# A change to a kernel

A Trainium2 kernel in raw Bass. Each change is traced through the code before it is run; then its result is given, and at the end why.

## The inputs

From the reference program:

~~~python
kernel_name = 'mk_adj_resnorm_d2_adj_r2_54c998'
~~~

The reference program's inputs, by name, type and shape:

~~~text
x: float32 [8, 2048, 128]
adj: float32 [8, 2048, 2048]
L0_gnn_W: float32 [128, 128]
L0_gnn_a: float32 [128, 1]
L0_gnn_ln_g: float32 [128]
L0_gnn_ln_b: float32 [128]
L0_gnn_W1: float32 [128, 128]
L0_gnn_b1: float32 [128]
L0_gnn_W2: float32 [128, 128]
L0_gnn_b2: float32 [128]
L0_gnn_W3: float32 [128, 128]
L0_gnn_b3: float32 [128]
L1_gnn_W_proj: float32 [128, 128]
L1_gnn_a_w: float32 [1, 65]
L1_gnn_bias: float32 [128]
~~~

## The kernel

This version passes the check below. Parts that the changes do not touch are left out, as marked.

~~~python
import concourse.bass as bass
from concourse import mybir
from contextlib import ExitStack
def build_program(nc, x, adj, W, a, ln_g, ln_b, W1, b1, W2, b2, W3, b3, W_proj, a_w, bias, out):
    fp32 = mybir.dt.float32
    bf16 = mybir.dt.bfloat16
    ALU = mybir.AluOpType
    ACT = mybir.ActivationFunctionType
    AX_X = mybir.AxisListType.X
    B, N, D = x.shape
    P = 128
    DH = (a_w.shape[1] - 1) // 2
    H = D // DH
    K = 64
    GT = 4
    GROUP = GT * P
    NB = N // GROUP
    NG = B * NB
    JT = N // P
    HA = DH + 1
    HR = D + 2 * H
    CHUNK = 4
    NC_ = JT // CHUNK
    EPS = 1e-5
    PAD = 1.0000001111620804e-05
    BIG = 2.0 ** 100
    TINY = 1e-30
    LAG = 3
    HP = H - 1
    x1_d = nc.dram_tensor("x1_scratch", [NG, P, GT * D], fp32).ap()
    h_d = nc.dram_tensor("h_scratch", [NG, P, GT * HR], fp32).ap()
    rho_d = nc.dram_tensor("rho_scratch", [B, H * JT, P], fp32).ap()
    x_g = x.rearrange("b (g t p) f -> (b g) p t f", p=P, t=GT)
    out_g = out.rearrange("b (g t p) f -> (b g) p t f", p=P, t=GT)
    h_b = h_d.rearrange("(b g) p c -> b p g c", g=NB)
    rho_b = rho_d.rearrange("b (h g t) i -> b g h (t i)", h=H, g=NB)
    adj_g = adj.rearrange("b (g t p) j -> (b g) p t j", p=P, t=GT)
    ctx = ExitStack()
    with ctx:
        def sb(name, shape, dt=fp32):
            return ctx.enter_context(nc.sbuf_tensor(name, shape, dt))
        def sem(name):
            return ctx.enter_context(nc.semaphore(name))
        def bc(ap, axis, shape):
            return ap.unsqueeze(axis).broadcast_to(shape)
        ident = sb("ident", [P, P])
        ones = sb("ones", [H, P])
        ones_row = sb("ones_row", [1, GROUP])
        tiny = sb("tiny", [P, 1])
        zero = sb("zero", [P, GT])
        mhalf = sb("mhalf", [P, GT])
        eps_c = sb("eps_c", [P, GT])
        pen_bias = sb("pen_bias", [P, 1])
        sgn_ident = sb("sgn_ident", [P, P], bf16)
        we_raw = sb("we_raw", [P, 1])
        we_s = sb("we_s", [P, 8])
        W_sb = sb("W_sb", [P, D + 1])
        WT = sb("WT", [P, D])
        a_sb = sb("a_sb", [P, 1])
        W1_sb = sb("W1_sb", [P, D])
        W2_sb = sb("W2_sb", [P, D])
        W3_sb = sb("W3_sb", [P, D])
        b1_sb = sb("b1_sb", [P, 1])
# ... lines 64 to 71 left out
        NX = 4
        X = [sb(f"X{r}", [P, H, GROUP]) for r in range(NX)]
        U = range(NB)
        assert NB == NX
        ST = [X[u][:, 0, :] for u in U]
# ... lines 77 to 84 left out
        rmx = [sb(f"rmx{u}", [P, GT]) for u in U]
        rsm = [sb(f"rsm{u}", [P, GT]) for u in U]
        S = [sb(f"S{u}", [P, GT, P]) for u in U]
        st6 = [sb(f"st6{u}", [P, GT, 6]) for u in U]
        mv = [sb(f"mv{u}", [P, GT, 2]) for u in U]
        ve = [sb(f"ve{u}", [P, GT]) for u in U]
        rstd = [sb(f"rstd{u}", [P, GT]) for u in U]
        NG_ = 4
        NE = 4
        NPEN = 4
        adj_sb = [sb(f"adj_sb{c}", [P, GT, CHUNK * P]) for c in range(NC_)]
        pen = [sb(f"pen{r}", [P, GT, P], bf16) for r in range(NPEN)]
        E = [sb(f"E{r}", [P, GROUP]) for r in range(NE)]
        G = [sb(f"G{r}", [P, GROUP]) for r in range(NG_)]
        RHO = sb("RHO", [P, 2, H, GROUP])
        hb = sb("hb", [P, JT, HR])
        lam = sb("lam", [P, JT, H])
        rho_n = sb("rho_n", [P, H * JT])
        rho_T = sb("rho_T", [H * JT, P])
        rm = sb("rm", [P, H])
        R4 = sb("R4", [H, 1])
        diagR = sb("diagR", [H, H])
        Rb = sb("Rb", [P, H])
        sig = sb("sig", [P, JT, H])
        s_next = sb("s_next", [P, JT, H])
        s_j = sb("s_j", [P, JT, H])
        v_j = sb("v_j", [P, JT, H])
        haug = sb("haug", [P, JT, H, HA])
# ... lines 113 to 131 left out
        psum = ctx.enter_context(nc.psum_tensor("psum", [P, 8, GROUP], fp32))
        bank = [psum[:, i, :] for i in range(8)]
        BA = bank[0:4]
        BB = bank[4:8]
        TA = bank[0:4]
        NT = len(TA)
        LB = bank[4:6]
        ACC = bank[6:8]
# ... lines 140 to 142 left out
        prep_dve = sem("prep_dve")
# ... lines 144 to 178 left out
        adj_in = [sem(f"adj_in{c}") for c in range(NC_)]
# ... lines 180 to 183 left out
        B_pool = sem("B_pool")
        B_dve = sem("B_dve")
        X_sb = sem("X_sb")
# ... lines 187 to 193 left out
        nat_sb = sem("nat_sb")
# ... lines 195 to 209 left out
        res_sb = sem("res_sb")
        x1_in = sem("x1_in")
        xbias_sb = sem("xbias_sb")
        evar = sem("evar")
        erstd_sb = sem("erstd_sb")
        o_done = sem("o_done")
        out_st = sem("out_st")
        dve_b = sem("dve_b")
        dve_e = sem("dve_e")
        pool_turn = sem("pool_turn")
        pool_e = sem("pool_e")
        N_WEIGHTS = 13 + 2 * H
        N_CONST = 15
        POOL0, DVE0, DVE_B, DVE_E, POOL_E = 12, 20, 3, 4, 3
        def chain(eng, semaphore, base):
            count = [0]
            def link(ins):
                count[0] += 1
                ins.then_inc(semaphore, 1)
                eng.wait_ge(semaphore, base + count[0])
            return link, count
        HEAD = 8
        def walk(eng, prepare, tile, epilogue):
            def step(b, g, ib, crossing):
                for k in range(HEAD, JT):
                    if crossing:
                        prepare(b + 1, k)
                    tile(b, g, ib, k, crossing)
                for k in range(HEAD):
                    tile(b + 1 if crossing else b, g + 1, 0 if crossing else ib + 1, k, crossing)
                    epilogue(g, k)
# ... lines 241 to 252 left out
            for k in range(HEAD):
                epilogue(NG - 1, k)
        def walk0(eng, first, middle, last, head=lambda: None):
            first(0)
            head()
            with eng.Fori(0, B - 1) as b:
                middle(b)
                first(b + 1)
                last(b)
            middle(B - 1)
            last(B - 1)
        def is_last(g):
            return isinstance(g, int) and g == NG - 1
        block = ctx.enter_context(nc.Block())
        @block.sync
        def _(sp):
            for dst, src in ((W_sb[:, 0:D], W), (a_sb[:], a), (W1_sb[:], W1), (W2_sb[:], W2), (W3_sb[:], W3),
                             (b1_sb[:], b1.unsqueeze(1)), (b2_sb[:], b2.unsqueeze(1)), (b3_row[:], b3.unsqueeze(0)),
                             (g_bc[:], ln_g.partition_broadcast(P)), (b_bc[:], ln_b.partition_broadcast(P)),
                             (bias_bc[:], bias.partition_broadcast(P)), (Wp_sb[:], W_proj),
                             (we_raw[:], a_w[0, 2 * DH:2 * DH + 1].partition_broadcast(P))):
                sp.dma_start(dst, src).then_inc(weights_in, 16)
# ... lines 275 to 287 left out
            with sp.Fori(0, B) as b:
                for u in U:
                    sp.wait_ge(xb_sb[u], b + 1)
                    sp.wait_ge(xT_ps[u], b + 1)
                    sp.wait_ge(scores_sb[u], b + 1)
                    sp.dma_start(xg[u], x_g[b * NB + u]).then_inc(x_in[u], 16)
                    for q in range(2):
                        at = b * (N * N) + (u * GROUP + q * K) * (N + 1)
# ... lines 296 to 298 left out
            def load_adj(g, c):
                sp.dma_start(adj_sb[c][:], adj_g[g][:, :, c * CHUNK * P:(c + 1) * CHUNK * P]).then_inc(adj_in[c], 16)
            LOAD_AT = (HEAD, HEAD + 1, HEAD + 4, HEAD + 6)
            def load_batch(b):
                sp.dma_start(hb[:].rearrange("p (g t) c -> p g (t c)", g=NB), h_b[b]).then_inc(hb_in, 16)
            for c in range(NC_):
                load_adj(0, c)
            for u in U:
                sp.wait_ge(stored[u], 2 * 16 * B + 1)
            sp.dma_start(x1b[:], x1_d[0]).then_inc(x1_in, 16)
            def load_rho(b, ib):
                sp.dma_start(RHO[:, ib % 2], rho_b[b][ib].partition_broadcast(P)).then_inc(rho_in, 16)
            def prepare(b, k):
                if k == HEAD:
                    if not (isinstance(b, int) and b == 0):
                        sp.wait_ge(haug_sb, 2 * NC_ * b)
                        sp.wait_ge(hsum_ps, b)
                        sp.wait_ge(lam_sb, b)
                    load_batch(b)
                if k == JT - 2:
                    sp.wait_ge(rho_sb, b + 1)
                    sp.dma_start(rho_d[b], rho_T[:]).then_inc(rho_st, 16)
                    sp.wait_ge(rho_st, 16 * (b + 1))
                    load_rho(b, 0)
            def tile(b, g, ib, k, crossing):
                if k in LOAD_AT and not is_last(g):
                    c = LOAD_AT.index(k)
                    sp.wait_ge(adjT_ps, JT * g + CHUNK * (c + 1))
                    load_adj(g + 1, c)
                if k == HEAD + 2 and not crossing and not is_last(g):
                    if not (isinstance(g, int) and g == 0):
                        sp.wait_ge(B_pool, JT * g + 1)
                        sp.wait_ge(B_dve, JT * g + 1)
                    load_rho(b, ib + 1)
            def epilogue(g, k):
                if k == HEAD - 1:
                    sp.wait_ge(o_done, GT * (g + 1))
                    sp.dma_start(out_g[g], o_sb[:]).then_inc(out_st, 16)
                    if not is_last(g):
                        sp.dma_start(x1b[:], x1_d[g + 1]).then_inc(x1_in, 16)
            walk(sp, prepare, tile, epilogue)
            sp.wait_ge(out_st, 16 * NG + 1)
        @block.gpsimd
        def _(pool):
            nc.gpsimd.memset(wlr[:], 0.0).then_inc(const_set, 1)
            nc.gpsimd.memset(ident[:], 0.0).then_inc(const_set, 1)
            nc.gpsimd.memset(ones[:], 1.0).then_inc(const_set, 1)
            nc.gpsimd.memset(ones_row[:], 1.0).then_inc(const_set, 1)
            nc.gpsimd.memset(tiny[:], TINY).then_inc(const_set, 1)
            nc.gpsimd.memset(mhalf[:], -0.5).then_inc(const_set, 1)
            nc.gpsimd.memset(zero[:], 0.0).then_inc(const_set, 1)
            nc.gpsimd.memset(eps_c[:], EPS).then_inc(const_set, 1)
            nc.gpsimd.memset(hmean[:], N * TINY).then_inc(const_set, 1)
            nc.gpsimd.memset(accU[:], 0.0).then_inc(const_set, 1)
            for u in U:
                nc.gpsimd.memset(S[u][:], 0.0).then_inc(const_set, 1)
            pool.wait_ge(const_set, N_CONST - 1)
            nc.gpsimd.affine_select(out=ident[:], in_=ident[:], compare_op=ALU.not_equal, fill=1.0, base=0,
                                    pattern=[[-1, P]], channel_multiplier=1).then_inc(const_set, 1)
            pool.wait_ge(weights_in, 16 * N_WEIGHTS)
            with pool.Fori(0, B) as b:
                link, steps = chain(pool, pool0, b * POOL0)
                for u in U:
                    pool.wait_ge(x_in[u], 3 * 16 * (b + 1))
                    pool.wait_ge(r_sb[u], b + 1)
                    nc.gpsimd.tensor_tensor(xb[u], xg[u], bc(b_bc[:], 1, [P, GT, D]), ALU.add).then_inc(xb_sb[u], 1)
                def z_rstd(u):
                    pool.wait_ge(var_z, GT * (NB * b + u + 1))
                    link(nc.gpsimd.tensor_tensor(ve[u][:], mv[u][:, :, 1], eps_c[:], ALU.add))
                    nc.gpsimd.tensor_tensor(rstd[u][:], ve[u][:], mhalf[:], ALU.pow).then_inc(rstd_z, 1)
                def residual(u):
                    pool.wait_ge(zn_sb[u], GT * (b + 1) + 1)
                    link(nc.gpsimd.tensor_tensor(zn[u], zn[u], bc(g_bc[:], 1, [P, GT, D]), ALU.mult))
                    nc.gpsimd.tensor_tensor(zn[u], zn[u], xb[u], ALU.add).then_inc(r_sb[u], 1)
                def r_rstd(u):
                    pool.wait_ge(var_r, GT * (NB * b + u + 1))
                    link(nc.gpsimd.tensor_tensor(ve[u][:], mv[u][:, :, 1], eps_c[:], ALU.add))
                    nc.gpsimd.tensor_tensor(rstd[u][:], ve[u][:], mhalf[:], ALU.pow).then_inc(rstd_r, 1)
                z_rstd(0)
                z_rstd(1)
# ... lines 379 to 389 left out
            def prepare(b, k):
                pass
            def tile(b, g, ib, k, crossing):
                m = JT * g + k
                if k == 0:
                    pool.wait_ge(rho_in, 16 * (g + 1))
                if not (isinstance(g, int) and g == 0 and k < NX):
                    pool.wait_ge(pv_done, m - NX + 1)
                pool.wait_ge(E_sb, m + 1)
                pool.sem_inc(pool_turn, 1)
                nc.gpsimd.tensor_tensor(X[k % NX][:, 0:HP, :], RHO[:, ib % 2, 0:HP, :],
                                        bc(E[k % NE][:], 1, [P, HP, GROUP]), ALU.mult).then_inc(B_pool, 1)
            def epilogue(g, k):
                link, steps = chain(pool, pool_e, g * POOL_E)
                if k == 2:
                    pool.wait_ge(x1_in, 16 * (g + 1))
                    nc.gpsimd.tensor_tensor(xbias[:], x1b[:], bc(bias_bc[:], 1, [P, GT, D]),
                                            ALU.add).then_inc(xbias_sb, 1)
                if k == 5:
                    pool.wait_ge(evar, GT * (g + 1))
                    link(nc.gpsimd.tensor_tensor(eve[:], emv[:, :, 1], eps_c[:], ALU.add))
                    link(nc.gpsimd.tensor_tensor(erstd[:], eve[:], mhalf[:], ALU.pow))
                    link(nc.gpsimd.tensor_tensor(eprod[:], emv[:, :, 0], erstd[:], ALU.mult))
                    nc.gpsimd.tensor_tensor(eshift[:], zero[:], eprod[:], ALU.subtract).then_inc(shift_sb, 1)
            walk(pool, prepare, tile, epilogue)
        @block.scalar
        def _(act):
            def copy(dst, src):
                return nc.scalar.activation(dst, src, ACT.Copy)
# ... lines 419 to 426 left out
            def first(b):
                for u in U:
                    act.wait_ge(xT_ps[u], b + 2)
                    act.wait_ge(z_ps[u], b + 1)
                    copy(act_T[u], BA[u]).then_inc(xT_sb, 1)
                for u in U:
                    act.wait_ge(wh_ps, NB * b + u + 1)
                    for half, bk in ((1, BA), (0, BB)):
                        copy(whe[u][:, 2 * half:2 * half + 2, :],
                             bk[u][:, 0:2 * (D + 1)].rearrange("p (t c) -> p t c", t=2)).then_inc(wh_sb, 1)
            def exp_blocks(b, u):
                act.wait_ge(scores_sb[u], b + 2)
                nc.scalar.activation(ex[u][:], ex[u][:], ACT.Exp).then_inc(exp_sb, 1)
            def middle(b):
                n = [NB * b + u + 1 for u in U]
                for u in U:
                    act.wait_ge(ST_ps, n[u])
                    copy(ST[u], BB[u]).then_inc(ST_sb, 1)
                for u in U:
                    act.wait_ge(oT_ps, n[u])
                    copy(act_T[u], BA[u]).then_inc(oT_sb, 1)
                for u in U:
                    act.wait_ge(y1_ps, n[u])
                    act.wait_ge(stored[u], 2 * 16 * b + 1)
                    nc.scalar.activation(yb[u], BB[u], ACT.Identity, bias=b1_sb[:]).then_inc(y1_b, 1)
                for u in U:
                    act.wait_ge(y2_ps, n[u])
                    nc.scalar.activation(yb[u], BA[u], ACT.Identity, bias=b2_sb[:]).then_inc(y2_b, 1)
            def last(b):
                n = [NB * b + u + 1 for u in U]
                for u in U:
                    act.wait_ge(x1_sb[u], GT * (b + 1))
                    act.dma_start(x1_d[NB * b + u], yb[u]).then_inc(stored[u], 16)
                    act.wait_ge(x1T_ps, n[u])
                    copy(x1T[u], BA[u]).then_inc(x1T_sb, 1)
                for u in U:
                    if not isinstance(b, int):
                        exp_blocks(b + 1, u)
                    act.wait_ge(h_ps, n[u])
                    for half, bk in ((0, BB), (1, BA)):
                        copy(h_o[u][:, 2 * half:2 * half + 2, :],
                             bk[u][:, 0:2 * HR].rearrange("p (t c) -> p t c", t=2)).then_inc(h_sb[u], 1)
                for u in U:
                    act.wait_ge(h_sb[u], 2 * b + 3)
                    act.dma_start(h_d[NB * b + u], h_o[u].rearrange("p t c -> p (t c)")).then_inc(stored[u], 16)
            def head():
                for u in U:
                    exp_blocks(0, u)
            walk0(act, first, middle, last, head)
            act.wait_ge(prep_dve, 10)
            def penalty(g, k):
                c = k // CHUNK
                act.wait_ge(adj_in[c], 16 * (g + 1))
                if not (isinstance(g, int) and g == 0 and k < NPEN):
                    act.wait_ge(adjT_ps, JT * g + k - NPEN + 1)
                nc.scalar.activation(pen[k % NPEN][:], adj_sb[c][:, :, (k % CHUNK) * P:(k % CHUNK + 1) * P],
                                     ACT.Relu, scale=-BIG, bias=pen_bias[:]).then_inc(pen_sb, 1)
            for k in range(NPEN):
                penalty(0, k)
            def prepare(b, k):
                if k == HEAD + 5:
                    act.wait_ge(lam_sb, b + 1)
                    nc.scalar.activation(rho_n[:].rearrange("p (h t) -> p h t", h=H), lam[:].rearrange("p t h -> p h t"),
                                         ACT.Exp, scale=-0.8).then_inc(rho_n_sb, 1)
                    if not (isinstance(b, int) and b == 0):
                        act.wait_ge(s_sb, b)
                        act.wait_ge(haug_sb, 2 * NC_ * b)
                    act.wait_ge(sig_sb, b + 1)
                    nc.scalar.activation(s_next[:], sig[:], ACT.Exp, scale=0.8).then_inc(sv_sb, 1)
                    nc.scalar.activation(v_j[:], sig[:], ACT.Exp, scale=0.2).then_inc(sv_sb, 1)
                if k == HEAD + 6:
                    act.wait_ge(rho_ps, b + 1)
                    if not (isinstance(b, int) and b == 0):
                        act.wait_ge(rho_st, 16 * b)
                    copy(rho_T[:], LB[0][0:H * JT, 0:P]).then_inc(rho_sb, 1)
                if k == HEAD + 7:
                    act.wait_ge(hsum_ps, b + 1)
                    nc.scalar.activation(hmean[:, :, 0:DH], LB[1][0:1, 0:D].rearrange("p (h d) -> p h d", h=H),
                                         ACT.Copy).then_inc(hmean_sb, 1)
            def tile(b, g, ib, k, crossing):
                m = JT * g + k
                if crossing and 3 <= k < 3 + NC_:
                    if k == 3:
                        act.wait_ge(hv_sb, b + 1)
                    q = slice((k - 3) * CHUNK, (k - 2) * CHUNK)
                    copy(haug[:, q, :, 0:DH], hb[:, q, 0:D].rearrange("p t (h d) -> p t h d", h=H)).then_inc(haug_sb, 1)
                    copy(haug[:, q, :, DH], v_j[:, q]).then_inc(haug_sb, 1)
                act.wait_ge(adjT_ps, m + 1)
                if not (isinstance(g, int) and g == 0 and k < NE):
                    act.wait_ge(B_pool, m - NE + 1)
                    act.wait_ge(B_dve, m - NE + 1)
                nc.scalar.activation(E[k % NE][:], TA[k % NT], ACT.Exp, scale=we_s[:, 3:4],
                                     bias=we_s[:, 5:6]).then_inc(E_sb, 1)
                if not (isinstance(g, int) and g == 0 and k < NG_):
                    act.wait_ge(X_sb, m - NG_ + 1)
                nc.scalar.activation(G[k % NG_][:], TA[k % NT], ACT.Exp, scale=we_s[:, 2:3],
                                     bias=we_s[:, 4:5]).then_inc(G_sb, 1)
                if k + NPEN < JT:
                    penalty(g, k + NPEN)
                elif not is_last(g):
                    penalty(g + 1, k + NPEN - JT)
            def epilogue(g, k):
                if k == 2:
                    act.wait_ge(pv_done, JT * (g + 1))
                    for a_ in range(2):
                        rows = slice(64 * a_, 64 * a_ + HA)
                        copy(accU[rows], psum[rows, 6:8, :]).then_inc(accU_sb, 1)
                if k == 4:
                    act.wait_ge(res_sb, 2 * g + 1)
                    for r in range(2):
                        act.wait_ge(nat_ps, 2 * g + r + 1)
                        copy(natO[:, r].rearrange("p t f -> p (t f)"), LB[r]).then_inc(nat_sb, 1)
                if k == 7:
                    act.wait_ge(shift_sb, g + 1)
                    act.wait_ge(out_st, 16 * g + 1)
                    for t in range(GT):
                        nc.scalar.activation(o_sb[:, t, :], lky[:, t, :], ACT.Identity, scale=erstd[:, t:t + 1],
                                             bias=eshift[:, t:t + 1]).then_inc(o_done, 1)
            walk(act, prepare, tile, epilogue)
        @block.vector
        def _(dve):
            V = nc.vector
            dve.wait_ge(weights_in, 16 * N_WEIGHTS)
            dve.wait_ge(const_set, N_CONST)
            link, _ = chain(dve, prep_dve, 0)
            w = [we_s[:, i:i + 1] for i in range(8)]
            link(V.tensor_scalar(w[0], we_raw[:], 0.0, 2.0, ALU.is_ge, ALU.mult))
            link(V.tensor_scalar(w[0], w[0], -1.0, None, ALU.add))
            link(V.tensor_scalar(w[1], we_raw[:], w[0], 1e-10, ALU.mult, ALU.max))
            link(V.tensor_scalar(w[2], w[1], w[0], None, ALU.mult))
            link(V.tensor_scalar(w[7], w[2], 0.0, None, ALU.max))
            link(V.tensor_scalar(w[3], w[2], 0.2, None, ALU.mult))
            link(V.tensor_scalar(w[4], w[7], -1.0, None, ALU.mult))
            link(V.tensor_scalar(w[5], w[7], -0.2, None, ALU.mult))
            link(V.tensor_scalar(sgn_ident[:], ident[:], w[0], -1.0, ALU.mult, ALU.mult))
            link(V.memset(pen_bias[:], BIG * PAD))
            def normalise(link, src, stats, mean_var, done):
                for t in range(GT):
                    V.bn_stats(stats[:, t, :], src(t))
                dve.drain()
                for t in range(GT):
                    V.bn_aggr(mean_var[:, t, :], stats[:, t, :]).then_inc(done, 1)
            with dve.Fori(0, B) as b:
                link, steps = chain(dve, dve0, b * DVE0)
                n = [NB * b + u + 1 for u in U]
                for u in U:
                    dve.wait_ge(wh_sb, 2 * n[u])
# ... lines 574 to 580 left out
                for u in U:
# ... lines 582 to 584 left out
                    for q in range(2):
                        rows = slice(q * K, (q + 1) * K)
                        V.tensor_tensor(S[u][rows, :, rows], ex[u][rows],
                                        bc(rsm[u][rows], 2, [K, GT, K]), ALU.mult).then_inc(soft_sb, 1)
                for u in U:
                    dve.wait_ge(y1_b, n[u])
                    V.scalar_tensor_tensor(act_T[u], yb[u], 0.01, yb[u], ALU.mult, ALU.max).then_inc(y1_sb, 1)
                for u in U:
                    dve.wait_ge(y2_b, n[u])
                    V.scalar_tensor_tensor(act_T[u], yb[u], 0.01, yb[u], ALU.mult, ALU.max).then_inc(y2_sb, 1)
                def z_stats(u):
                    dve.wait_ge(z_ps[u], b + 2)
                    normalise(link, lambda t: BB[u][:, t * D:(t + 1) * D], st6[u], mv[u], var_z)
                def z_norm(u):
                    dve.wait_ge(rstd_z, n[u])
                    for t in range(GT):
                        V.tensor_scalar(zn[u][:, t, :], BB[u][:, t * D:(t + 1) * D], mv[u][:, t, 0:1],
                                        rstd[u][:, t:t + 1], ALU.subtract, ALU.mult).then_inc(zn_sb[u], 1)
                def r_stats(u):
                    dve.wait_ge(r_sb[u], b + 2)
                    normalise(link, lambda t: zn[u][:, t, :], st6[u], mv[u], var_r)
                def r_norm(u):
                    dve.wait_ge(rstd_r, n[u])
                    for t in range(GT):
                        V.tensor_scalar(zn[u][:, t, :], zn[u][:, t, :], mv[u][:, t, 0:1],
                                        rstd[u][:, t:t + 1], ALU.subtract, ALU.mult).then_inc(x1_sb[u], 1)
                z_stats(0)
                z_stats(1)
# ... lines 613 to 627 left out
            def prepare(b, k):
                link, steps = chain(dve, dve_b, b * DVE_B)
                if k == HEAD + 1:
                    dve.wait_ge(hb_in, 16 * (b + 1))
                    V.reduce_max(rm[:], hb[:, :, D:D + H].rearrange("p t h -> p h t"), AX_X).then_inc(rm_sb, 1)
                if k == HEAD + 2:
                    dve.wait_ge(rmT_ps, b + 1)
                    link(V.reduce_max(R4[:], LB[0][0:H, 0:P], AX_X))
                    V.tensor_scalar(diagR[:], ident[0:H, 0:H], R4[:], None, ALU.mult).then_inc(diag_sb, 1)
                if k == HEAD + 3:
                    steps[0] = 1
                    dve.wait_ge(Rb_ps, b + 1)
                    link(V.tensor_copy(Rb[:], LB[0][:, 0:H]))
                    link(V.tensor_tensor(lam[:], hb[:, :, D + H:HR], bc(Rb[:], 1, [P, JT, H]), ALU.add))
                    V.tensor_scalar(lam[:], lam[:], we_s[:, 7:8], -100.0, ALU.add, ALU.max).then_inc(lam_sb, 1)
                    V.tensor_tensor(sig[:], hb[:, :, D:D + H], bc(Rb[:], 1, [P, JT, H]),
                                    ALU.subtract).then_inc(sig_sb, 1)
                if k == HEAD + 6:
                    dve.wait_ge(hsum_ps, b + 1)
                    dve.wait_ge(sv_sb, 2 * (b + 1))
                    h_rows = hb[:, :, 0:D].rearrange("p t (h d) -> p t h d", h=H)
                    V.tensor_tensor(h_rows, h_rows, bc(v_j[:], 3, [P, JT, H, DH]), ALU.mult).then_inc(hv_sb, 1)
            def tile(b, g, ib, k, crossing):
                m = JT * g + k
                slot = X[k % NX]
                if k == 0:
                    dve.wait_ge(rho_in, 16 * (g + 1))
                    if crossing:
                        dve.wait_ge(sv_sb, 2 * (b + 1))
                        if not (isinstance(g, int) and g == 0):
                            dve.wait_ge(X_sb, m)
                        V.tensor_copy(s_j[:], s_next[:]).then_inc(s_sb, 1)
                        dve.wait_ge(s_sb, b + 1)
                if not (isinstance(g, int) and g == 0 and k < NX):
                    dve.wait_ge(pv_done, m - NX + 1)
                dve.wait_ge(E_sb, m + 1)
                V.tensor_tensor(slot[:, HP, :], RHO[:, ib % 2, HP, :], E[k % NE][:], ALU.mult).then_inc(B_dve, 1)
                dve.wait_ge(G_sb, m + 1)
                dve.wait_ge(B_pool, m + 1)
                for h in range(H):
                    if h == HP:
                        dve.wait_ge(B_dve, m + 1)
                    ins = V.scalar_tensor_tensor(slot[:, h, :], G[k % NG_][:], s_j[:, k, h:h + 1], slot[:, h, :],
                                                 ALU.mult, ALU.max)
                ins.then_inc(X_sb, 1)
            def epilogue(g, k):
                if k == 3:
                    link, steps = chain(dve, dve_e, g * DVE_E)
                    dve.wait_ge(nat_sb, 2 * (g + 1))
                    parts = natO[:].rearrange("p r t (a d) -> p r t a d", a=2)
                    link(V.reciprocal(rden[:], parts[:, :, :, :, DH]))
                    heads = res[:].rearrange("p t (r a d) -> p r t a d", r=2, a=2)
                    for r in range(2):
                        V.tensor_tensor(heads[:, r], parts[:, r, :, :, 0:DH], bc(rden[:, r], 3, [P, GT, 2, DH]),
                                        ALU.mult).then_inc(res_sb, 1)
                    dve.wait_ge(res_sb, 2 * (g + 1) + 1)
                    dve.wait_ge(xbias_sb, g + 1)
                    link(V.tensor_tensor(res[:], res[:], xbias[:], ALU.add))
                    link(V.scalar_tensor_tensor(lky[:], res[:], 0.5, res[:], ALU.mult, ALU.max))
                    link(V.tensor_tensor(lky[:], lky[:], x1b[:], ALU.add))
                    normalise(link, lambda t: lky[:, t, :], est6, emv, evar)
                    assert steps[0] == DVE_E, steps
            walk(dve, prepare, tile, epilogue)
        @block.tensor
        def _(pe):
            T = nc.tensor
            def mm(o, l, r, start=True, stop=True):
                return T.matmul(o, l, r, start=start, stop=stop)
            pe.wait_ge(weights_in, 16 * N_WEIGHTS)
            pe.wait_ge(const_set, N_CONST)
            T.transpose(bank[0][:, 0:D], W_sb[:, 0:D], ident[:]).then_inc(prep_pe, 1)
            T.transpose(bank[1][:, 0:D], Wp_sb[:], ident[:]).then_inc(prep_pe, 1)
            mm(bank[2][:, 0:2 * H], Wp_sb[:], wlr[:]).then_inc(prep_pe, 1)
            pe.wait_ge(prep_act, 1)
            mm(bank[3][:, 0:1], WT[:], a_sb[:]).then_inc(prep_pe, 1)
            pe.wait_ge(prep_act, 4)
            def tsl(t):
                return slice(t * P, (t + 1) * P)
            def first(b):
                for u in U:
                    pe.wait_ge(x_in[u], 3 * 16 * (b + 1))
                    for t in range(GT):
                        ins = T.transpose(BA[u][:, tsl(t)], xg[u][:, t, :], ident[:])
                    ins.then_inc(xT_ps[u], 1)
                for u in U:
                    pe.wait_ge(xT_sb, NB * b + u + 1)
                    for t in (2, 3, 0, 1):
                        if t == 0:
                            pe.wait_ge(zn_sb[u], GT * b + 1)
                        at = (t % 2) * (D + 1)
                        ins = mm((BB, BA)[t // 2][u][:, at:at + D + 1], act_T[u][:, tsl(t)], W_sb[:])
                    ins.then_inc(wh_ps, 1)
            def middle(b):
                n = [NB * b + u + 1 for u in U]
                for u in U:
                    pe.wait_ge(soft_sb, 2 * n[u])
                    pe.wait_ge(h_sb[u], 2 * b + 1)
                    for t in range(GT):
                        ins = T.transpose(BB[u][:, tsl(t)], S[u][:, t, :], ident[:])
                    ins.then_inc(ST_ps, 1)
                for u in U:
                    pe.wait_ge(ST_sb, n[u])
                    for t in range(GT):
                        ins = mm(BA[u][:, tsl(t)], whe[u][:, t, 0:D], ST[u][:, tsl(t)])
                    ins.then_inc(oT_ps, 1)
                for u in U:
                    pe.wait_ge(oT_sb, n[u])
                    mm(BB[u], W1_sb[:], act_T[u]).then_inc(y1_ps, 1)
                for u in U:
                    pe.wait_ge(y1_sb, n[u])
                    mm(BA[u], W2_sb[:], act_T[u]).then_inc(y2_ps, 1)
                for u in U:
                    pe.wait_ge(y2_sb, n[u])
                    for t in range(GT):
                        z = BB[u][:, tsl(t)]
                        mm(z, act_T[u][:, tsl(t)], W3_sb[:], stop=False)
                        mm(z, ST[u][:, tsl(t)], whe[u][:, t, 0:D], start=False, stop=False)
                        ins = mm(z, ones_row[0:1, 0:P], b3_row[:], start=False)
                    ins.then_inc(z_ps[u], 1)
            def last(b):
                n = [NB * b + u + 1 for u in U]
                for u in U:
                    pe.wait_ge(x1_sb[u], GT * (b + 1))
                    if isinstance(b, int):
                        pe.wait_ge(wh_sb, 2 * NB * B)
                    else:
                        pe.wait_ge(wh_sb, 2 * (NB * (b + 1) + u + 1))
                    for t in range(GT):
                        ins = T.transpose(BA[u][:, tsl(t)], zn[u][:, t, :], ident[:])
                    ins.then_inc(x1T_ps, 1)
                for u in U:
                    pe.wait_ge(x1T_sb, n[u])
                    for t in range(GT):
                        at = (t % 2) * HR
                        ins = mm((BB, BA)[t // 2][u][:, at:at + HR], x1T[u][:, tsl(t)], WpT[:])
                    ins.then_inc(h_ps, 1)
            walk0(pe, first, middle, last)
            for u in U:
                pe.wait_ge(h_sb[u], 2 * B + 1)
            pe.wait_ge(prep_dve, 10)
            def transpose_adj(g, k):
                m = JT * g + k
                c = k // CHUNK
                pe.wait_ge(pen_sb, m + 1)
                if not (isinstance(g, int) and g == 0 and k < NT):
                    pe.wait_ge(G_sb, m - NT + 1)
                for t in range(GT):
                    o = TA[k % NT][:, tsl(t)]
                    a0 = (k % CHUNK) * P
                    T.matmul(o, adj_sb[c][:, t, a0:a0 + P], ident[:], is_transpose=True, start=True, stop=False)
                    ins = mm(o, pen[k % NPEN][:, t, :], sgn_ident[:], start=False)
                ins.then_inc(adjT_ps, 1)
            for k in range(LAG):
                transpose_adj(0, k)
            def prepare(b, k):
                if k == HEAD + 1:
                    pe.wait_ge(rm_sb, b + 1)
                    T.transpose(LB[0][0:H, 0:P], rm[:], ident[:]).then_inc(rmT_ps, 1)
                if k == HEAD + 2:
                    pe.wait_ge(diag_sb, b + 1)
                    mm(LB[0][:, 0:H], ones[:], diagR[:]).then_inc(Rb_ps, 1)
                if k == HEAD + 3:
                    pe.wait_ge(rho_n_sb, b + 1)
                if HEAD + 1 <= k < HEAD + 5:
                    for t in range(GT):
                        j = (k - HEAD - 1) * GT + t
                        ins = mm(LB[1][0:1, 0:D], tiny[:], hb[:, j, 0:D], start=(j == 0), stop=(j == JT - 1))
                    if j == JT - 1:
                        ins.then_inc(hsum_ps, 1)
                    if k == HEAD + 3:
                        T.transpose(LB[0][0:H * JT, 0:P], rho_n[:], ident[:]).then_inc(rho_ps, 1)
            def tile(b, g, ib, k, crossing):
                m = JT * g + k
                if k + LAG < JT:
                    transpose_adj(g, k + LAG)
                elif not is_last(g):
                    transpose_adj(g + 1, k + LAG - JT)
                if k == 0:
                    if crossing:
                        pe.wait_ge(hmean_sb, b + 1)
                        pe.wait_ge(haug_sb, 2 * NC_ * b + 2)
                    if not (isinstance(g, int) and g == 0):
                        pe.wait_ge(accU_sb, 2 * g)
                    for h in range(H):
                        rows = slice(64 * (h % 2), 64 * (h % 2) + HA)
                        mm(ACC[h // 2][rows, :], hmean[:, h, :], ones_row[:], stop=False)
                if k == CHUNK and crossing:
                    pe.wait_ge(haug_sb, 2 * NC_ * (b + 1))
                pe.wait_ge(X_sb, m + 1)
                for h in range(H):
                    rows = slice(64 * (h % 2), 64 * (h % 2) + HA)
                    ins = mm(ACC[h // 2][rows, :], haug[:, k, h, :], X[k % NX][:, h, :], start=False, stop=(k == JT - 1))
                ins.then_inc(pv_done, 1)
            def epilogue(g, k):
                if k == 0:
                    pe.wait_ge(accU_sb, 2 * (g + 1))
                    for r in range(2):
                        for t in range(GT):
                            ins = T.transpose(LB[r][:, tsl(t)], accU[:, r, tsl(t)], ident[:])
                        ins.then_inc(nat_ps, 1)
            walk(pe, prepare, tile, epilogue)
_INS = ['x', 'adj', 'L0_gnn_W', 'L0_gnn_a', 'L0_gnn_ln_g', 'L0_gnn_ln_b', 'L0_gnn_W1', 'L0_gnn_b1', 'L0_gnn_W2',
        'L0_gnn_b2', 'L0_gnn_W3', 'L0_gnn_b3', 'L1_gnn_W_proj', 'L1_gnn_a_w', 'L1_gnn_bias']
def kernel(**inputs):
# ... lines 832 to 837 left out
    for name in _INS:
        a = _np.ascontiguousarray(inputs[name])
        arrays[f"in_{name}_dram"] = a
        args.append(nc.dram_tensor(f"in_{name}_dram", a.shape, _mybir.dt.from_np(a.dtype), kind="ExternalInput").ap())
    shape = tuple(inputs['x'].shape)
    args.append(nc.dram_tensor("out_0_dram", shape, _mybir.dt.float32, kind="ExternalOutput").ap())
# ... lines 844 to 847 left out
~~~

## The check

Each version is built for the chip and then run in the instruction-level simulator with its race detector on. The run must end, and the outputs must be finite and agree with the reference within bounds. A version can fail by a data race, a semaphore race, a deadlock, NaN or inf, wrong values, a read of memory that it has not written, or a refusal by the build. The simulator fills memory that was never written with NaN and refuses most reads of bytes that still belong to an earlier tile.

## Change 1, to the kernel above

~~~diff
--- before.py
+++ after.py
@@ -27,6 +27,10 @@
     TINY = 1e-30
     LAG = 3
     HP = H - 1
+    DIRECT = {6: 0, 7: 1, 12: 0, 13: 1, 15: 2}
+    EARLY = (6, 7)
+    LATE = (12, 13, 15)
+    RELIEF = (7, 13)
     x1_d = nc.dram_tensor("x1_scratch", [NG, P, GT * D], fp32).ap()
     h_d = nc.dram_tensor("h_scratch", [NG, P, GT * HR], fp32).ap()
     rho_d = nc.dram_tensor("rho_scratch", [B, H * JT, P], fp32).ap()
@@ -51,6 +55,7 @@
         mhalf = sb("mhalf", [P, GT])
         eps_c = sb("eps_c", [P, GT])
         pen_bias = sb("pen_bias", [P, 1])
+        neg_ident = sb("neg_ident", [P, P], bf16)
         sgn_ident = sb("sgn_ident", [P, P], bf16)
         we_raw = sb("we_raw", [P, 1])
         we_s = sb("we_s", [P, 8])
@@ -91,7 +96,8 @@
         rstd = [sb(f"rstd{u}", [P, GT]) for u in U]
         NG_ = 4
         NE = 4
-        NPEN = 4
+        NPEN = 8
+        LEAD = 4
         adj_sb = [sb(f"adj_sb{c}", [P, GT, CHUNK * P]) for c in range(NC_)]
         pen = [sb(f"pen{r}", [P, GT, P], bf16) for r in range(NPEN)]
         E = [sb(f"E{r}", [P, GROUP]) for r in range(NE)]
@@ -99,6 +105,8 @@
         RHO = sb("RHO", [P, 2, H, GROUP])
         hb = sb("hb", [P, JT, HR])
         lam = sb("lam", [P, JT, H])
+        row_bias = sb("row_bias", [P, GT])
+        B_nat = [sb(f"B_nat{r}", [P, GT, P]) for r in range(3)]
         rho_n = sb("rho_n", [P, H * JT])
         rho_T = sb("rho_T", [H * JT, P])
         rm = sb("rm", [P, H])
@@ -216,6 +224,9 @@
         out_st = sem("out_st")
         dve_b = sem("dve_b")
         dve_e = sem("dve_e")
+        row_bias_sb = sem("row_bias_sb")
+        BT_early = sem("BT_early")
+        BT_late = sem("BT_late")
         pool_turn = sem("pool_turn")
         pool_e = sem("pool_e")
         N_WEIGHTS = 13 + 2 * H
@@ -261,6 +272,8 @@
                 last(b)
             middle(B - 1)
             last(B - 1)
+        def direct(k, crossing):
+            return k in EARLY or (k in LATE and not crossing)
         def is_last(g):
             return isinstance(g, int) and g == NG - 1
         block = ctx.enter_context(nc.Block())
@@ -327,8 +340,7 @@
                     load_adj(g + 1, c)
                 if k == HEAD + 2 and not crossing and not is_last(g):
                     if not (isinstance(g, int) and g == 0):
-                        sp.wait_ge(B_pool, JT * g + 1)
-                        sp.wait_ge(B_dve, JT * g + 1)
+                        sp.wait_ge(X_sb, JT * g + 1)
                     load_rho(b, ib + 1)
             def epilogue(g, k):
                 if k == HEAD - 1:
@@ -397,8 +409,9 @@
                     pool.wait_ge(pv_done, m - NX + 1)
                 pool.wait_ge(E_sb, m + 1)
                 pool.sem_inc(pool_turn, 1)
-                nc.gpsimd.tensor_tensor(X[k % NX][:, 0:HP, :], RHO[:, ib % 2, 0:HP, :],
-                                        bc(E[k % NE][:], 1, [P, HP, GROUP]), ALU.mult).then_inc(B_pool, 1)
+                heads = HP - 1 if direct(k, crossing) and k in RELIEF else HP
+                nc.gpsimd.tensor_tensor(X[k % NX][:, 0:heads, :], RHO[:, ib % 2, 0:heads, :],
+                                        bc(E[k % NE][:], 1, [P, heads, GROUP]), ALU.mult).then_inc(B_pool, 1)
             def epilogue(g, k):
                 link, steps = chain(pool, pool_e, g * POOL_E)
                 if k == 2:
@@ -473,7 +486,7 @@
                 for u in U:
                     exp_blocks(0, u)
             walk0(act, first, middle, last, head)
-            act.wait_ge(prep_dve, 10)
+            act.wait_ge(prep_dve, 11)
             def penalty(g, k):
                 c = k // CHUNK
                 act.wait_ge(adj_in[c], 16 * (g + 1))
@@ -481,7 +494,12 @@
                     act.wait_ge(adjT_ps, JT * g + k - NPEN + 1)
                 nc.scalar.activation(pen[k % NPEN][:], adj_sb[c][:, :, (k % CHUNK) * P:(k % CHUNK + 1) * P],
                                      ACT.Relu, scale=-BIG, bias=pen_bias[:]).then_inc(pen_sb, 1)
-            for k in range(NPEN):
+            def rows_last_head(k):
+                for t in range(GT):
+                    nc.scalar.activation(B_nat[DIRECT[k]][:, t, :],
+                                         adj_sb[k // CHUNK][:, t, (k % CHUNK) * P:(k % CHUNK + 1) * P],
+                                         ACT.Exp, scale=we_s[:, 3:4], bias=row_bias[:, t:t + 1])
+            for k in range(LEAD):
                 penalty(0, k)
             def prepare(b, k):
                 if k == HEAD + 5:
@@ -513,18 +531,22 @@
                     copy(haug[:, q, :, DH], v_j[:, q]).then_inc(haug_sb, 1)
                 act.wait_ge(adjT_ps, m + 1)
                 if not (isinstance(g, int) and g == 0 and k < NE):
-                    act.wait_ge(B_pool, m - NE + 1)
-                    act.wait_ge(B_dve, m - NE + 1)
+                    act.wait_ge(X_sb, m - NE + 1)
                 nc.scalar.activation(E[k % NE][:], TA[k % NT], ACT.Exp, scale=we_s[:, 3:4],
                                      bias=we_s[:, 5:6]).then_inc(E_sb, 1)
-                if not (isinstance(g, int) and g == 0 and k < NG_):
-                    act.wait_ge(X_sb, m - NG_ + 1)
                 nc.scalar.activation(G[k % NG_][:], TA[k % NT], ACT.Exp, scale=we_s[:, 2:3],
                                      bias=we_s[:, 4:5]).then_inc(G_sb, 1)
-                if k + NPEN < JT:
-                    penalty(g, k + NPEN)
+                if k == 1:
+                    nc.scalar.activation(row_bias[:], lam[:, bass.ts(ib, GT), HP], ACT.Identity, scale=-0.8,
+                                         bias=we_s[:, 5:6]).then_inc(row_bias_sb, 1)
+                if direct(k + LEAD, crossing):
+                    if k + LEAD == EARLY[0]:
+                        act.wait_ge(row_bias_sb, g + 1)
+                    rows_last_head(k + LEAD)
+                if k + LEAD < JT:
+                    penalty(g, k + LEAD)
                 elif not is_last(g):
-                    penalty(g + 1, k + NPEN - JT)
+                    penalty(g + 1, k + LEAD - JT)
             def epilogue(g, k):
                 if k == 2:
                     act.wait_ge(pv_done, JT * (g + 1))
@@ -559,6 +581,7 @@
             link(V.tensor_scalar(w[4], w[7], -1.0, None, ALU.mult))
             link(V.tensor_scalar(w[5], w[7], -0.2, None, ALU.mult))
             link(V.tensor_scalar(sgn_ident[:], ident[:], w[0], -1.0, ALU.mult, ALU.mult))
+            link(V.tensor_scalar(neg_ident[:], ident[:], -1.0, None, ALU.mult))
             link(V.memset(pen_bias[:], BIG * PAD))
             def normalise(link, src, stats, mean_var, done):
                 for t in range(GT):
@@ -638,6 +661,8 @@
                     steps[0] = 1
                     dve.wait_ge(Rb_ps, b + 1)
                     link(V.tensor_copy(Rb[:], LB[0][:, 0:H]))
+                    if not (isinstance(b, int) and b == 0):
+                        dve.wait_ge(row_bias_sb, NB * b)
                     link(V.tensor_tensor(lam[:], hb[:, :, D + H:HR], bc(Rb[:], 1, [P, JT, H]), ALU.add))
                     V.tensor_scalar(lam[:], lam[:], we_s[:, 7:8], -100.0, ALU.add, ALU.max).then_inc(lam_sb, 1)
                     V.tensor_tensor(sig[:], hb[:, :, D:D + H], bc(Rb[:], 1, [P, JT, H]),
@@ -661,14 +686,24 @@
                 if not (isinstance(g, int) and g == 0 and k < NX):
                     dve.wait_ge(pv_done, m - NX + 1)
                 dve.wait_ge(E_sb, m + 1)
-                V.tensor_tensor(slot[:, HP, :], RHO[:, ib % 2, HP, :], E[k % NE][:], ALU.mult).then_inc(B_dve, 1)
+                is_direct = direct(k, crossing)
+                own = HP if not is_direct else HP - 1 if k in RELIEF else None
+                if own is not None:
+                    V.tensor_tensor(slot[:, own, :], RHO[:, ib % 2, own, :], E[k % NE][:], ALU.mult).then_inc(B_dve, 1)
                 dve.wait_ge(G_sb, m + 1)
                 dve.wait_ge(B_pool, m + 1)
+                if is_direct and k in EARLY:
+                    dve.wait_ge(BT_early, 2 * g + EARLY.index(k) + 1)
+                elif is_direct:
+                    dve.wait_ge(BT_late, 3 * (b * (NB - 1) + ib) + LATE.index(k) + 1)
                 for h in range(H):
-                    if h == HP:
+                    if h == own:
                         dve.wait_ge(B_dve, m + 1)
-                    ins = V.scalar_tensor_tensor(slot[:, h, :], G[k % NG_][:], s_j[:, k, h:h + 1], slot[:, h, :],
+                    rho_E = LB[DIRECT[k] % 2] if h == HP and is_direct else slot[:, h, :]
+                    ins = V.scalar_tensor_tensor(slot[:, h, :], G[k % NG_][:], s_j[:, k, h:h + 1], rho_E,
                                                  ALU.mult, ALU.max)
+                    if h == 0 and own is None:
+                        ins.then_inc(B_dve, 1)
                 ins.then_inc(X_sb, 1)
             def epilogue(g, k):
                 if k == 3:
@@ -764,7 +799,7 @@
             walk0(pe, first, middle, last)
             for u in U:
                 pe.wait_ge(h_sb[u], 2 * B + 1)
-            pe.wait_ge(prep_dve, 10)
+            pe.wait_ge(prep_dve, 11)
             def transpose_adj(g, k):
                 m = JT * g + k
                 c = k // CHUNK
@@ -777,6 +812,12 @@
                     T.matmul(o, adj_sb[c][:, t, a0:a0 + P], ident[:], is_transpose=True, start=True, stop=False)
                     ins = mm(o, pen[k % NPEN][:, t, :], sgn_ident[:], start=False)
                 ins.then_inc(adjT_ps, 1)
+            def transpose_last_head(g, k, counter):
+                for t in range(GT):
+                    o = LB[DIRECT[k] % 2][:, tsl(t)]
+                    T.matmul(o, B_nat[DIRECT[k]][:, t, :], ident[:], is_transpose=True, start=True, stop=False)
+                    ins = mm(o, pen[k % NPEN][:, t, :], neg_ident[:], start=False)
+                ins.then_inc(counter, 1)
             for k in range(LAG):
                 transpose_adj(0, k)
             def prepare(b, k):
@@ -802,6 +843,10 @@
                     transpose_adj(g, k + LAG)
                 elif not is_last(g):
                     transpose_adj(g + 1, k + LAG - JT)
+                if direct(k + 2, crossing):
+                    if k + 2 == EARLY[0] and not (isinstance(g, int) and g == 0):
+                        pe.wait_ge(nat_sb, 2 * g)
+                    transpose_last_head(g, k + 2, BT_early if k + 2 in EARLY else BT_late)
                 if k == 0:
                     if crossing:
                         pe.wait_ge(hmean_sb, b + 1)
~~~

### Trace

1. The hunks in order.
- Constants: `DIRECT = {6: 0, 7: 1, 12: 0, 13: 1, 15: 2}`, `EARLY`, `LATE`, `RELIEF`.
- New SBUF: `neg_ident` bf16, `row_bias` [P, GT], three `B_nat` [P, GT, P]. `NPEN` goes 4 to 8, and `LEAD = 4` is new.
- New semaphores: `row_bias_sb`, `BT_early`, `BT_late`. New helper: `direct(k, crossing)`.
- SP: the RHO reload waits on `X_sb` in place of `B_pool` and `B_dve`.
- Pool: `heads` is one smaller on direct tiles in RELIEF.
- ACT: `prep_dve` 11; `rows_last_head` reads `adj_sb` and writes `B_nat`; E waits on `X_sb`; `row_bias` is made at k = 1; penalties run at `LEAD`.
- DVE: `neg_ident`, a `lam` overwrite wait, `own`, BT waits, head HP read from `LB`, a B_dve increment.
- PE: `prep_dve` 11; `transpose_last_head` writes `LB` at tile k-2 from `B_nat`, `pen` and `neg_ident`.

2. Sizes. `assert NB == NX` gives NB = 4, so JT = 16, CHUNK = 4, NC_ = 4. Chunk 1 holds k = 4..7 and chunk 3 holds k = 12..15. New SBUF per partition: 256 B `neg_ident`, 16 B `row_bias`, 6144 B `B_nat`, and 4 x 1024 B of extra `pen`, about 10.3 KiB. Buffer lines are left out, so the total cannot be formed.

3. prep_dve: DVE links ten ops in the old code (nine tensor_scalar, one memset). `neg_ident` makes eleven, and both waits read 11. Closed.

4. pen ring with 8 slots. Can `penalty(k)` overwrite pen[k%8] before `transpose_last_head(k-8)` has read it? The explicit wait covers only transpose_adj(k-8), issued at PE tile k-11, while the new reader is at PE tile k-10. The penalty is issued in ACT tile k-4, after `act.wait_ge(adjT_ps, m + 1)`, that is, transpose_adj(k-4) from PE tile k-7. The Trainium skill's TensorE page has matmuls start and complete in program order, so the reader at k-10 has finished. Closed by that wait.

5. B_nat write to PE read. For k = 6 ACT writes at tile 2, before `penalty(g, 6)`. PE reads at tile 4, after `transpose_adj(g, 7)` waited pen_sb >= 16g+8, meaning penalty 7 has completed. ACT's queue is strict FIFO, so the rows are done. The same arithmetic holds for 12, 13 and 15; at 15, PE tile 13 is past pen_sb 16g+16 from tile 12.

6. B_nat overwritten. Slot 0: rows(12) at ACT tile 8 follows adjT for tile 8, issued at PE tile 5, after the read at PE tile 4. Slot 1: rows(13) at tile 9 follows adjT 9 from PE tile 6, and the read was at tile 5. The next group's rows(6) at tile 2 follows adjT 2 from PE tile 15, and the read of 12 was at tile 10. No overlap.

7. adj_sb, the other operand of the new ACT reads. Which wait orders the load of `adj_sb[c]` before `rows_last_head`? The only printed wait on the load is inside penalty: `act.wait_ge(adj_in[c], 16 * (g + 1))`. In tile the order is `rows_last_head(k + LEAD)`, then `penalty(g, k + LEAD)`.
- k+LEAD = 6 (tile 2): penalties 4 and 5 already waited on adj_in[1]. Ordered.
- 7 likewise.
- 12 (tile 8, not crossing): c = 12 // 4 = 3. The preceding penalties were 8..11, all waiting on adj_in[2]. penalty(12), the first of chunk 3 to wait adj_in[3] >= 16(g+1), comes after the read. So `rows_last_head(12)` reads `adj_sb[3]` knowing only adj_in[3] >= 16g, from the previous group.
- 13 and 15 come after penalty(12). Ordered.

8. Is k = 12 ordered in another way? Take g = 1. SP issues `load_adj(1, 3)` at k = 14 of group 0, incrementing only adj_in[3]. At ACT tile 8 of group 1, ACT has waited on adjT_ps up to 16+9, on X_sb, and on adj_in[0..2]. adjT_ps 25 rests on pen_sb up to 25, penalty(8), which used chunk 2. Pool and DVE chains carry rho_in for group 1, issued at k = 10 of group 0, before this load. x1_in and out_st issued after the load are waited on later in group 1's epilogue. No chain contains that DMA's completion. The Trainium skill's DMA page says two DMAs through the same engine are not ordered and only the full semaphore count shows landing. The ACT read and the DMA write of `adj_sb[3]` are thus unordered. Group 0 lacks the adj_in[3] wait likewise.

9. How it shows: the load is issued many tiles earlier, so the bytes probably land in time and values may well be right. The race detector judges order and not luck.

10. The reverse direction: load_adj(g+1, 3) waits adjT_ps >= 16g+16, which rests on pen_sb 16g+16, after rows(15). Closed.

11. LB banks 4 and 5. T_last(6) at PE tile 4 waits `nat_sb, 2 * g`, covering ACT's reads of LB from the previous epilogue. T_last(12) into LB[0] at tile 10 follows X_sb of tile 9, so DVE's read of 6 is over; T_last(15) at tile 13 follows X_sb of tile 12. In a crossing group LATE is off, and prepare at k = 9 follows X_sb of 6 and 7. Banks are kept apart.

12. Counters. BT_late takes 3 per noncrossing group: `3 * (b * (NB - 1) + ib)` with ib 0..2, and ib = 3 in the final group gives 9B, consistent if that group runs noncrossing (walk is partly left out). BT_early is 2 per group. B_dve gains one per tile in either branch, `own is None` using the h = 0 op. X_sb m-NE+1 implies B_pool and B_dve of that tile, since DVE waited for both. row_bias_sb reaches NB*b after group 4b-1, as the `lam` overwrite needs.

13. Deadlock at `nat_sb, 2 * g`: ACT epilogue 4 needs ACT tile 4, whose adjT came from PE tile 1 and whose X_sb is tile 0's. PE has passed those. No cycle.

14. Weighing: only steps 7 and 8 remain open. The missing order on `adj_sb[3]` at k = 12 recurs in every noncrossing group and does not depend on the schedule. The forecast is a data race between SP's adjacency load and ACT's `rows_last_head(12)`.

Verdict before the run: it fails with a data race (chance of passing: 5 in 100).

### Result

The version failed with a data race.

~~~text
RaceCondition: Single-core race (core 0)
READ(adj_sb3) without proper synchronization with prior op WRITE(adj_sb3) that updates adj_in3 to 32, but this READ only waited on adj_in3 >= 16. The prior op is SDMA packets on HWDGE queue of SP (qSPDynamicHW) engines 0,1,2,3,4,5,6,7,8,9,10,11,12,13,14,15 (#129 on engine 0).
Prior Instruction I-282 :  SP DMACopy out=[dt.float32@adj_sb3_set:[[2048, 128], [512, 4], [1, 512]], R64[SP_bcreg0_lo:SP_bcreg0_hi]] in=[dt.float32@in_adj_dram_set:R[SP_tmp_280][[2048, 128], [262144, 4], [1, 512]], R64[SP_bcreg0_lo:SP_bcreg0_hi]] queue=qSPDynamicHW mode=Copy oob_is_err=True cce_op=AluOpType.bypass single_packet=False ant_dge_precooked=True  update:S[adj_in3]+=16
Current Instruction I-1559 : ACT Activation out=[dt.float32@B_nat0_set:[[512, 128], [1, 128]]] in=[dt.float32@adj_sb3_set:[[2048, 128], [1, 128]], dt.float32@row_bias_set:[[4, 128], [1, 1]], dt.float32@we_s_set+3:[[8, 128], [1, 1]], 0] func=ActivationFunctionType.Exp 
~~~

## Trying a fix

Step 7 found this: the `adj_sb3` read is `rows_last_head(12)`, and its `adj_in3 >= 16` comes from the previous group, while I-282 raises it to 32. The repair must wait on the tile's own chunk before the rows; moving `penalty` ahead would break step 5's ordering through `pen_sb`.

~~~diff
--- before.py
+++ after.py
@@ -543,4 +543,5 @@
                     if k + LEAD == EARLY[0]:
                         act.wait_ge(row_bias_sb, g + 1)
+                    act.wait_ge(adj_in[(k + LEAD) // CHUNK], 16 * (g + 1))
                     rows_last_head(k + LEAD)
                 if k + LEAD < JT:
~~~

Tile 8 now waits for `adj_in[3]` at `16 * (g + 1)` before it reads chunk 3; the waits for 6, 7, 13 and 15 repeat ones already met. `penalty(g, 12)` needs the same count next, and SP issues that load in the previous group, so no cycle arises. No count or space changes. What remains is a hidden second fault, in the left-out part of `walk` or in values, and the printed order of `LB`, `B_nat` and `pen` speaks against one. Chance of passing: 88 in 100.

The patched version passed the check.

The pass confirms that the missing wait was the fault and that no second one lay behind it in the simulator; the patched version was not run on a chip. The patch cures it and gives up only reading chunk 3 before its load lands. "would break step 5's ordering" is false: `transpose_last_head(k)` follows X_sb of tile k-3, hence E_sb after the rows. The move would break step 10's order, for 15: its rows would come after the `pen_sb` count on which `load_adj(g + 1, 3)` rests.

## Why change 1 failed

Only the full completion count proves that a DMA landed, and a reader must be ordered after the landing: this comes from the Trainium skill's DMA page and the message. Before the change ACT read `adj_sb` only in `penalty`, after its wait, and PE only after `pen_sb`. A chip has the same hole, and a late load would give group 0's rows; with the load issued many tiles earlier, that is likely rare (not run).

The trace in hindsight. The forecast before the change's run was right. Step 7 decided it, and step 8 followed group 1, the group in the message.

Step 14 is likely false where it says the fault "recurs in every noncrossing group". Group 0 has no such wait, but is likely ordered another way. `load_rho(0, 0)` follows `load_adj(0, 3)` on SP, and DVE waits `rho_in` before tile 0. By the DMA page an engine's semaphore write lands after its earlier writes. That rests on both DMAs using all 16 engines, printed only for `load_adj(1, 3)`.

The result settles the order doubt of step 9; the pass of the patched version supports steps 4 to 6 and 10 to 13. One reason in step 12 is false: on tiles with `own is None` (6, 12, 15) DVE waits for `B_pool` only. Its conclusion stands, since DVE itself raises `B_dve` there, with its h = 0 op ahead of the one that raises `X_sb`, and reads no `E`.

To carry over. When a new read of a DMA-filled buffer is placed ahead of the instruction that carries the load's wait, check the first tile of each chunk: later tiles inherit the wait, while the first needs a wait of its own or an order by another path.
